# A change to a kernel

A Trainium2 kernel in raw Bass. Each change is traced through the code before it is run; then its result is given, and at the end why.

## The reference

~~~python
import numpy as np
import jax
import jax.numpy as jnp
def _softmax(x, axis=-1):
    return jax.nn.softmax(x, axis=axis)
def _gelu(x):
    return jax.nn.gelu(x, approximate=True)
def _silu(x):
    return jax.nn.silu(x)
def _sigmoid(x):
    return jax.nn.sigmoid(x)
def _layernorm(x, axis=-1, eps=1e-05):
    m = jnp.mean(x, axis=axis, keepdims=True)
    v = jnp.var(x, axis=axis, keepdims=True)
    return (x - m) / jnp.sqrt(v + eps)
def _scatter_add(tgt, idx, src, axis=0):
    return tgt.at[idx].add(src)
def _segment_sum(src, seg, n):
    return jax.ops.segment_sum(src, seg, n)
kernel_name = 'mk_seq_postln_d1_jaxref_r4_eec7fc'
def setup_inputs(seed: int=0):
    np.random.seed(seed)
    _w = jnp.asarray
    def _L0_attn_setup():
        import jax, jax.numpy as jnp
        import numpy as np
        B, T, C = (2, 512, 256)
        N_HEAD = 16
        HEAD_DIM = C // N_HEAD
        ATTN_MODE = 'local'
        LOCAL_ATTN_CTX = 64
        def build_mask(n, attn_mode, local_attn_ctx):
            i = jnp.arange(n)[:, None]
            j = jnp.arange(n)[None, :]
            causal = j <= i
            if attn_mode == 'all':
                return causal
            if attn_mode == 'local':
                return causal & (j >= i - local_attn_ctx)
            if attn_mode == 'strided':
                return causal & (j % local_attn_ctx == 0)
            raise ValueError(attn_mode)
        key = jax.random.key(seed)
        k1, k2, k3 = jax.random.split(key, 3)
        s = 0.02
        return {'x': jax.random.normal(k1, (B, T, C), dtype=jnp.float32), 'W_attn': jax.random.normal(k2, (C, 3 * C), dtype=jnp.float32) * s, 'b_attn': jnp.zeros((3 * C,), dtype=jnp.float32), 'W_proj': jax.random.normal(k3, (C, C), dtype=jnp.float32) * s, 'b_proj': jnp.zeros((C,), dtype=jnp.float32)}
    _L0_attn_in = _L0_attn_setup()
    def _L0_ffn_setup():
        import jax, jax.numpy as jnp
        import numpy as np
        LN_EPS = 1e-12
        key = jax.random.key(seed)
        ks = jax.random.split(key, 8)
        B, S, H, I, E = (4, 512, 256, 1024, 8)
        sH = 1.0 / np.sqrt(H)
        sI = 1.0 / np.sqrt(I)
        return {'hidden_states': jax.random.normal(ks[0], (B, S, H), dtype=jnp.float32), 'Wr': jax.random.uniform(ks[1], (E, H), jnp.float32, -sH, sH), 'W1': jax.random.uniform(ks[2], (E, H, I), jnp.float32, -sH, sH), 'b1': jax.random.uniform(ks[3], (E, I), jnp.float32, -sH, sH), 'Wo': jax.random.uniform(ks[4], (I, H), jnp.float32, -sI, sI), 'bo': jax.random.uniform(ks[5], (H,), jnp.float32, -sI, sI), 'gamma': jnp.ones((H,), jnp.float32), 'beta': jnp.zeros((H,), jnp.float32)}
    _L0_ffn_in = _L0_ffn_setup()
    _d = {'L0_attn_x': _L0_attn_in['x'], 'L0_attn_W_attn': _L0_attn_in['W_attn'], 'L0_attn_b_attn': _L0_attn_in['b_attn'], 'L0_attn_W_proj': _L0_attn_in['W_proj'], 'L0_attn_b_proj': _L0_attn_in['b_proj'], 'L0_ffn_Wr': _L0_ffn_in['Wr'], 'L0_ffn_W1': _L0_ffn_in['W1'], 'L0_ffn_b1': _L0_ffn_in['b1'], 'L0_ffn_Wo': _L0_ffn_in['Wo'], 'L0_ffn_bo': _L0_ffn_in['bo'], 'L0_ffn_gamma': _L0_ffn_in['gamma'], 'L0_ffn_beta': _L0_ffn_in['beta']}
    _x0 = _d['L0_attn_x']
    _d['L0_attn_x'] = jax.random.normal(jax.random.fold_in(jax.random.key(seed), 1), (2, 2048, 256), dtype=_x0.dtype)
    del _x0
    return _d
def reference(L0_attn_x, L0_attn_W_attn, L0_attn_b_attn, L0_attn_W_proj, L0_attn_b_proj, L0_ffn_Wr, L0_ffn_W1, L0_ffn_b1, L0_ffn_Wo, L0_ffn_bo, L0_ffn_gamma, L0_ffn_beta):
    def _L0_attn_ref(x, W_attn, b_attn, W_proj, b_proj):
        import jax, jax.numpy as jnp
        import numpy as np
        B, T, C = (2, 512, 256)
        N_HEAD = 16
        HEAD_DIM = C // N_HEAD
        ATTN_MODE = 'local'
        LOCAL_ATTN_CTX = 64
        def build_mask(n, attn_mode, local_attn_ctx):
            i = jnp.arange(n)[:, None]
            j = jnp.arange(n)[None, :]
            causal = j <= i
            if attn_mode == 'all':
                return causal
            if attn_mode == 'local':
                return causal & (j >= i - local_attn_ctx)
            if attn_mode == 'strided':
                return causal & (j % local_attn_ctx == 0)
            raise ValueError(attn_mode)
        b, t, c = x.shape
        qkv = x @ W_attn + b_attn
        q, k, v = jnp.split(qkv, 3, axis=-1)
        def heads(a):
            return a.reshape(b, t, N_HEAD, HEAD_DIM).transpose(0, 2, 1, 3)
        q, k, v = (heads(q), heads(k), heads(v))
        scale = 1.0 / np.sqrt(HEAD_DIM)
        scores = jnp.einsum('bhtd,bhsd->bhts', q, k) * scale
        mask = build_mask(t, ATTN_MODE, LOCAL_ATTN_CTX)
        scores = jnp.where(mask[None, None], scores, -jnp.inf)
        attn = jax.nn.softmax(scores, axis=-1)
        out = jnp.einsum('bhts,bhsd->bhtd', attn, v)
        out = out.transpose(0, 2, 1, 3).reshape(b, t, c)
        return out @ W_proj + b_proj
    def _L0_ffn_ref(hidden_states, Wr, W1, b1, Wo, bo, gamma, beta):
        import jax, jax.numpy as jnp
        import numpy as np
        LN_EPS = 1e-12
        B, S, H = hidden_states.shape
        E = Wr.shape[0]
        x = hidden_states.reshape(-1, H)
        router_logits = x @ Wr.T
        expert_idx = jnp.argmax(jax.nn.softmax(router_logits, axis=-1), axis=-1)
        inter = jnp.zeros((x.shape[0], W1.shape[2]), dtype=x.dtype)
        for e in range(E):
            mask = (expert_idx == e)[:, None].astype(x.dtype)
            inter = inter + mask * jax.nn.gelu(x @ W1[e] + b1[e], approximate=False)
        y = inter @ Wo + bo + x
        mu = jnp.mean(y, axis=-1, keepdims=True)
        var = jnp.mean(jnp.square(y - mu), axis=-1, keepdims=True)
        out = (y - mu) * jax.lax.rsqrt(var + LN_EPS) * gamma + beta
        return out.reshape(B, S, H)
    x = L0_attn_x
    x = _layernorm(x + _L0_attn_ref(x, L0_attn_W_attn, L0_attn_b_attn, L0_attn_W_proj, L0_attn_b_proj), axis=-1)
    x = _layernorm(x + _L0_ffn_ref(x, L0_ffn_Wr, L0_ffn_W1, L0_ffn_b1, L0_ffn_Wo, L0_ffn_bo, L0_ffn_gamma, L0_ffn_beta), axis=-1)
    return x
_drawn_inputs = setup_inputs
def setup_inputs(seed=0):
    import zlib
    import numpy as np
    out = dict(_drawn_inputs(seed))
    spreads = {'L0_attn_b_attn': (0.0, 0.1),
     'L0_attn_b_proj': (0.0, 0.1),
     'L0_ffn_gamma': (1.0, 0.2),
     'L0_ffn_beta': (0.0, 0.1)}
    factors = {'L0_attn_W_attn': 3.177, 'L0_ffn_b1': 8.0, 'L0_ffn_bo': 5.907}
    for name, (base, spread) in spreads.items():
        noise = np.random.default_rng([zlib.crc32(name.encode()), seed]).standard_normal(out[name].shape)
        drawn = base * np.exp(spread * noise) if base else spread * noise
        out[name] = jnp.asarray(drawn.astype(out[name].dtype))
    for name, factor in factors.items():
        out[name] = (out[name] * factor).astype(out[name].dtype)
    return out
~~~

## The kernel

This version passes the check below. Parts that the changes do not touch are left out, as marked.

~~~python
import concourse.bass as bass
from concourse import mybir
from contextlib import ExitStack
def attention_then_routed_ffn(
    nc: bass.Bass,
    x: bass.AP,
    w_attn: bass.AP,
    b_attn: bass.AP,
    w_proj: bass.AP,
    b_proj: bass.AP,
    w_router: bass.AP,
    w1: bass.AP,
# ... lines 13 to 18 left out
):
# ... lines 20 to 23 left out
    AX = mybir.AxisListType
    P = 128
    B, T, C = x.shape
    E, _, I = w1.shape
    N = B * T
    HEADS = 16
    HD = C // HEADS
    BLK = 64
    SCALE = float(HD) ** -0.5
    TILES = N // P
    SEQ = T // P
    CC = C // P
    PAIRS = HEADS // 2
    STRIPS = PAIRS // CC
    UNITS_T = CC * 2
    STACK = 3 * HD
    MROWS = STACK + BLK
    ALIGNED = 2 * STACK
    LEAD = 4
# ... lines 43 to 48 left out
    ENTRIES = TILES + 2 * MIXED
# ... lines 50 to 53 left out
    W_UP = 64.0
    W_DOWN = 1.0 / W_UP
    DEN = 1.0 / 256
    EPS_OUTER, EPS_FFN = 1e-5, 1e-12
    ONE, MASKED = 32768.0, -65504.0
    SHUT = -1e30
    ROW = C + 1
    NO_TOKEN = 1 << 20
    UNITS = E * CC
# ... lines 63 to 69 left out
    def wait(eng, sem, count):
        if not isinstance(count, int) or count > 0:
            eng.wait_ge(sem, count)
    ctx = ExitStack()
    with ctx:
        def sb(name, shape, dt):
            return ctx.enter_context(nc.sbuf_tensor(name, shape, dt))
        def sem(name):
            return ctx.enter_context(nc.semaphore(name))
# ... lines 79 to 81 left out
        wp = [sb(f"wp_{s}", [P, CC, C + E], f16) for s in ("hi", "lo")]
# ... lines 83 to 85 left out
        wp_in = w1s[1][:, UNITS - 5, :].bitcast(f32).rearrange("p (k c) -> p k c", c=C)
        wpT = w1s[1][:, UNITS - 6, :].bitcast(f32).rearrange("p (c r) -> p c r", c=CC)
        bvT, bpT = (w1s[1][:, UNITS - 7, n * 2 * C:(n + 1) * 2 * C].bitcast(f32).rearrange("p (k t) -> p k t", k=CC)
# ... lines 89 to 93 left out
        bp = sb("bp", [P, C], f32)
# ... lines 95 to 97 left out
        wr_in = sb("wr_in", [E, C], f32)
        wr_mean = sb("wr_mean", [E, 1], f32)
        lb = sb("lb", [P, E], f32)
        wrT = sb("wrT", [P, CC, E], f32)
        b1_in = sb("b1_in", [E * IC, P], f32)
        b1T = sb("b1T", [P, E * IC], f32)
        ident = sb("ident", [P, P], f32)
        ident_b = sb("ident_b", [P, P], bf16)
        shut = sb("shut", [1, P], bf16)
        sel = sb("sel", [P, 2 * UNITS_T, 32], f32)
        spread = sb("spread", [P, UNITS_T, P], f16)
        before = sb("before", [P, P], bf16)
        ones_b = sb("ones_b", [P, P], bf16)
        fill = sb("fill", [P, ROW], f32)
# ... lines 112 to 122 left out
        mx = [sb(f"mx{k}", [P, P - ALIGNED], bf16) for k in range(2)]
# ... lines 124 to 144 left out
        lx = sb("lx", [P, 4, E], f32)
# ... lines 146 to 180 left out
        base = sb("base", [1, ENTRIES], i32)
# ... lines 182 to 212 left out
        ps = ctx.enter_context(nc.psum_tensor("ps", [P, 8, 512], f32))
# ... lines 214 to 218 left out
        ps_v = ps[:, 1, 0:C + E]
        ps_s = [ps[:, k, :] for k in (2, 5, 2, 3)]
        ps_t = [ps[:, k, :] for k in (4, 5, 3, 7)]
        ps_num = ps[:, 6, 0:UNITS_T * BLK].rearrange("p (u q) -> p u q", u=UNITS_T)
        ps_den = ps[:, 6, 448:448 + BLK]
# ... lines 224 to 233 stand in the diff
        ps_sx = [ps[:, 6 + k, 0:CC * P].rearrange("p (k t) -> p k t", k=CC) for k in range(2)]
        qk_w_ld, v_w_ld, attn_w_ld = sem("qk_w_ld"), sem("v_w_ld"), sem("attn_w_ld")
        small_ld, ffn_w_ld = sem("small_ld"), sem("ffn_w_ld")
# ... lines 237 to 247 left out
        consts_done, consts_step, masks_done, zeros_done, less_step = sem("consts_done"), sem("consts_step"), sem("masks_done"), sem("zeros_done"), sem("less_step")
        ident_done, bqk_clear = sem("ident_done"), sem("bqk_clear")
        last_done = sem("last_done")
# ... lines 251 to 256 stand in the diff
        v_done, v_out = sem("v_done"), sem("v_out")
        s_done, mx_done, mxT_done, mxT_out = sem("s_done"), sem("mx_done"), sem("mxT_done"), sem("mxT_out")
# ... lines 259 to 264 left out
        lx_done, lg_done = sem("lx_done"), sem("lg_done")
# ... lines 266 to 283 left out
        QK_LOADS, ATTN_LOADS, SMALL_LOADS, FFN_LOADS = 2, 3, 2, 4
        QK_STORES, ROW_STORES = 6, 3
        N_CONSTS = 1
        def apart(eng):
            eng.wait_ge(attn_w_ld, 16 * ATTN_LOADS)
        def a_tile(t):
            return 0 <= t < TILES
        def upto(t):
            return min(t + 1, TILES)
        FIRST, LAST = -LEAD, TILES + 2
# ... lines 294 to 319 left out
        def _(sp):
# ... lines 321 to 427 left out
            for j in range(SLOT_TILES):
# ... lines 429 to 443 left out
                if 0 <= e < E:
                    at = sp.value_load(pad_at[0:1, e:e + 1], min_val=0, max_val=SLOTS - P)
                    sp.dma_start(slots[bass.ds(at, P), :], fill[:, :]).then_inc(pad_st, 16)
# ... lines 447 to 449 left out
        def _(pool):
            step = [0]
            def link(ins):
                step[0] += 1
                ins.then_inc(consts_step, 1)
                pool.wait_ge(consts_step, step[0])
            nc.gpsimd.memset(ones16[:, :], 1.0)
            link(nc.gpsimd.memset(ident[:, :], 0.0))
            nc.gpsimd.affine_select(out=ident[:, :], in_=ident[:, :], compare_op=ALU.not_equal, fill=1.0,
                                    base=0, pattern=[[-1, P]], channel_multiplier=1).then_inc(ident_done, 1)
# ... lines 460 to 462 left out
            for sign, base in ((1, STACK), (-1, BLK - STACK)):
                link(nc.gpsimd.affine_select(
                    out=mask_w.rearrange("p (t k) -> p t k", k=P), in_=mask_w.rearrange("p (t k) -> p t k", k=P),
                    compare_op=ALU.is_ge, fill=MASKED, base=base, pattern=[[0, 2], [sign, P]], channel_multiplier=-sign))
            link(nc.gpsimd.memset(ident_w, 0.0))
            link(nc.gpsimd.affine_select(
                out=ident_w.rearrange("p (t k) -> p t k", k=BLK), in_=ident_w.rearrange("p (t k) -> p t k", k=BLK),
# ... lines 470 to 475 stand in the diff
                link(nc.gpsimd.tensor_copy(
                    last_rows[:, b, :, :, :],
                    mask_w[ALIGNED:P, 0:P].unsqueeze(1).unsqueeze(1).broadcast_to([P - ALIGNED, STRIPS, CC, P])))
                link(nc.gpsimd.affine_select(
                    out=last_rows[:, b, :, :, :], in_=last_rows[:, b, :, :, :], compare_op=ALU.not_equal, fill=-ONE,
                    base=ALIGNED - MROWS - STRIPS * b, pattern=[[-1, STRIPS], [-2 * STRIPS, CC], [0, P]],
# ... lines 482 to 497 stand in the diff
            link(nc.gpsimd.affine_select(out=sel[:, :, :], in_=sel[:, :, :], compare_op=ALU.is_ge, fill=0.0,
                                         base=0, pattern=[[-4, 2 * UNITS_T], [1, 32]], channel_multiplier=0))
            link(nc.gpsimd.affine_select(out=sel[:, :, :], in_=sel[:, :, :], compare_op=ALU.is_ge, fill=0.0,
                                         base=3, pattern=[[4, 2 * UNITS_T], [-1, 32]], channel_multiplier=0))
            link(nc.gpsimd.memset(spread[:, :, :], 0.0))
            for u in range(UNITS_T):
                for part in range(2):
                    link(nc.gpsimd.affine_select(
                        out=spread[:, u, :].rearrange("p (i e d) -> p i e d", e=2, d=HD),
                        in_=spread[:, u, :].rearrange("p (i e d) -> p i e d", e=2, d=HD),
                        compare_op=ALU.not_equal, fill=W_DOWN * DEN, base=-8 * u - part,
                        pattern=[[-32, STRIPS], [-4, 2], [0, HD]], channel_multiplier=1))
# ... lines 510 to 513 left out
            link(nc.gpsimd.affine_select(out=before[:, :], in_=ones_b[:, :], compare_op=ALU.is_ge, fill=0.0,
                                         base=-1, pattern=[[1, P]], channel_multiplier=-1))
# ... lines 516 to 536 left out
            count_up(second[:, :].rearrange("p (t h) -> p t h", h=2), [[0, MIXED], [HALF, 2]]).then_inc(consts_done, 1)
            pool.wait_ge(consts_done, N_CONSTS)
# ... lines 539 to 543 left out
            pool.wait_ge(attn_w_ld, 16 * ATTN_LOADS)
# ... lines 545 to 620 left out
        def _(act):
            act.dma_start(wr_in[:, :], w_router).then_inc(small_ld, 16)
            act.dma_start(b1_in[:, :], b1.rearrange("e (k p) -> (e k) p", p=P)).then_inc(small_ld, 16)
            act.wait_ge(qk_w_ld, 16 * QK_LOADS)
            nc.scalar.activation(wa[0][:, :, 0:2 * C], wa_in[:, :, 0:2 * C], ACT.Copy, scale=W_UP).then_inc(whi_done, 1)
            act.wait_ge(bqk_clear, 1)
            nc.scalar.activation(bqk[0:1, :], bqk_in[:, :], ACT.Copy, scale=W_UP).then_inc(whi_done, 1)
            for it in range(FIRST, LAST + 1):
                def exps(step):
# ... lines 630 to 636 left out
                    nc.scalar.activation(probs[:, u, :, :, :], ps_t[step].rearrange("p (i e q) -> p i e q", i=STRIPS, e=2),
                                         ACT.Exp, scale=SCALE).then_inc(exp_done, 1)
                def maxima_rows(b):
                    q = qs[it // 2 % 2][ALIGNED:P, :, it % 2 * P + b * BLK:it % 2 * P + b * BLK + BLK]
                    nc.scalar.activation(q.rearrange("p (i h) n -> p i h n", i=STRIPS),
                                         ps_mx.rearrange("p e m n -> p (e m) n").unsqueeze(1)
                                         .broadcast_to([P - ALIGNED, STRIPS, 2 * CC, BLK]),
                                         ACT.Copy, scale=1.0 / ONE).then_inc(mxT_out, 1)
                new, sent = it + LEAD, it - 3
                for t in turned(it):
                    act.wait_ge(xT_done, t + 1)
                    wait(act, v_done, t - 3)
                    nc.scalar.activation(xT[t % 4][0][:, :, :], ps_x(t), ACT.Copy).then_inc(xh_done, 1)
# ... lines 650 to 661 left out
                if it == FIRST + 1:
                    act.wait_ge(v_w_ld, 16)
                    nc.scalar.activation(wa[0][:, :, 2 * C:3 * C], wa_in[:, :, 2 * C:3 * C], ACT.Copy, scale=W_UP)\
                        .then_inc(whi_done, 1)
                if it == FIRST + 2:
                    act.wait_ge(setupT_done, 1)
                    ps_wrT = ps[:, 1, 0:CC * E].rearrange("p (k e) -> p k e", k=CC)
# ... lines 669 to 679 stand in the diff
                        .then_inc(whi_done, 1)
                if a_tile(it + 1):
                    m = it + 1
                    act.wait_ge(v_done, m + 1)
                    if m == 0:
                        act.wait_ge(consts_done, N_CONSTS)
# ... lines 686 to 694 stand in the diff
                    maxima_rows(0)
                    maxima_rows(1)
                n = it - 1
                if a_tile(n):
                    act.wait_ge(rdenT_done, n + 1)
                    wait(act, att_done, n)
                    nc.scalar.activation(rdenT[:, :, :], ps_rden, ACT.Copy).then_inc(rdenT_out, 1)
# ... lines 702 to 709 left out
                if it == FIRST + 1:
                    act.wait_ge(last_done, 1)
                    for e, t in ((0, 0), (0, 1), (1, 0), (1, 1)):
                        last = nc.scalar.activation(window_rows(0, 0, e, t), last_rows[:, 0, :, :, :], ACT.Copy)
                    last.then_inc(window_done[0], 1)
                if cur:
                    exps(1)
# ... lines 717 to 722 stand in the diff
                    wait(act, h_done, 2 * j + 2)
                    nc.scalar.activation(sT[p][0][:, :, :], ps_sx[p], ACT.Copy).then_inc(sh_done, 1)
                if up:
# ... lines 726 to 730 left out
                    for half in range(2):
# ... lines 732 to 743 left out
                        nc.scalar.activation(h[1 - p][0][:, ics[0]:ics[-1] + 1, :],
                                             g[1 - p][:, ics[0]:ics[-1] + 1, :], ACT.Copy).then_inc(hh_done, 1)
# ... lines 746 to 749 left out
        def _(dve):
            dve.wait_ge(ident_done, 1)
            nc.vector.tensor_reduce(less[:, :], ident[:, 1:P:4], AX.X, ALU.add).then_inc(less_step, 1)
            dve.wait_ge(less_step, 1)
            nc.vector.tensor_scalar(less[:, :], less[:, :], -1.0, None, ALU.mult).then_inc(less_step, 1)
            dve.wait_ge(less_step, 2)
            nc.vector.memset(ks[0][0:ALIGNED, 0, :, 0:BLK], 0.0).then_inc(zeros_done, 1)
            dve.wait_ge(whi_done, 1)
            for k in range(CC):
# ... lines 759 to 770 stand in the diff
                        return
                    u = unit(step)[2]
                    dve.wait_ge(s_done, 4 * it + step + 1)
                    wait(dve, mxT_done, it - 1)
                    at = MROWS - ALIGNED + STRIPS * u
# ... lines 776 to 778 left out
                new, done, old = it + LEAD, it - 1, it - 2
                def router_x(m):
                    dve.wait_ge(v_out, m + 1)
                    wait(dve, lg_done, m - 3)
                    nc.vector.tensor_tensor(lx[:, m % 4, :], ps_v[:, C:C + E], lb[:, :], ALU.add).then_inc(lx_done, 1)
# ... lines 784 to 790 left out
                if a_tile(old):
# ... lines 792 to 794 left out
                    nc.vector.scalar_tensor_tensor(y[old % 2][:, :], ps_proj[:, 0:C], W_DOWN, xin[old % XRING],
                                                   ALU.mult, ALU.add).then_inc(y_done, 1)
                    dve.wait_ge(lx_done, old + 1)
                    wait(dve, is_top_done, old // 2)
                    nc.vector.tensor_tensor(logits[:, old % 2, :], ps_proj[:, C:C + E], lx[:, old % 4, :], ALU.add)\
                        .then_inc(lg_done, 1)
                if it == FIRST:
# ... lines 802 to 809 stand in the diff
                    wait(dve, rdenp_done, done)
                    nc.vector.reciprocal(rden[:, :], ps_den).then_inc(rden_done, 1)
                    dve.wait_ge(rden_done, done + 1)
                    nc.vector.tensor_copy(rden_hi[:, :], rden[:, :]).then_inc(rdenh_done, 1)
                    dve.wait_ge(rdenh_done, done + 1)
                    nc.vector.scalar_tensor_tensor(rden_parts[:, :], rden_hi[:, :], less[:, :], rden[:, :],
                                                   ALU.mult, ALU.add).then_inc(rdenp_done, 1)
                if a_tile(old):
                    dve.wait_ge(y_done, old + 1)
                    nc.vector.bn_stats(stats[:, :], y[old % 2][:, :]).then_inc(bn_done, 1)
                    apart(dve)
# ... lines 821 to 827 stand in the diff
                    dve.wait_ge(lg_done, old + 1)
                    wait(dve, is_top_done, pair)
                    nc.vector.tensor_reduce(top[:, :], logits[:, :, :], AX.X, ALU.max).then_inc(top_done, 1)
# ... lines 831 to 836 left out
                    nc.vector.tensor_tensor(pick[:, :, :], is_top[:, :, :], desc[:, :].unsqueeze(1).broadcast_to([P, 2, E]),
                                            ALU.mult).then_inc(pick_done, 1)
                    dve.wait_ge(pick_done, pair + 1)
                    nc.vector.tensor_reduce(first[:, :], pick[:, :, :], AX.X, ALU.max).then_inc(first_done, 1)
# ... lines 841 to 846 left out
                if a_tile(done):
                    piece, cols = done // 2, slice(done % 2 * I // 2, (done % 2 + 1) * I // 2)
                    dve.wait_ge(w1h_done, done + 1)
# ... lines 850 to 852 left out
                if a_tile(done):
                    dve.wait_ge(rdenT_out, done + 1)
                    wait(dve, al_done, done)
                    nc.vector.tensor_tensor(att[:, :, :], ps_num, rdenT[:, :, :], ALU.mult).then_inc(att_done, 1)
                if a_tile(old) and old % 2 == 1:
# ... lines 858 to 863 left out
                    nc.vector.tensor_tensor(placed[:, :, :], place[pair % 2][:, 0:2, :], onehot[:, 1:3, :], ALU.mult)\
                        .then_inc(placed_done, 1)
                    apart(dve)
                    dve.wait_ge(placed_done, pair + 1)
# ... lines 868 to 873 stand in the diff
                    hi, lo = (qk[new // 2 % 2][s][:, :, :, new % 2 * P:new % 2 * P + P].rearrange("p w m t -> p (w m) t")
                              for s in range(2))
                    nc.vector.scalar_tensor_tensor(lo, ps_qk(new).rearrange("p w m t -> p (w m) t"), W_DOWN, hi,
                                                   ALU.mult, ALU.subtract)\
                        .then_inc(qkl_done, 1)
                if it == FIRST + 1:
# ... lines 880 to 883 left out
                    dve.wait_ge(whi_done, 3)
# ... lines 885 to 887 left out
                    last.then_inc(wlo_done, 1)
                if it == FIRST + 2:
                    dve.wait_ge(setupT_out, 1)
                    nc.vector.scalar_tensor_tensor(wa[1][:, :, 3 * C:3 * C + E],
                                                   ps[:, 1, 0:CC * E].rearrange("p (k e) -> p k e", k=CC), W_UP,
                                                   wa[0][:, :, 3 * C:3 * C + E], ALU.mult, ALU.subtract).then_inc(wlo_done, 1)
# ... lines 894 to 913 stand in the diff
                                                   wo[0][:, wo_piece(it), :], ALU.mult, ALU.subtract).then_inc(wlo_done, 1)
            step = [0]
            def link(ins):
                step[0] += 1
                ins.then_inc(table_step, 1)
                dve.wait_ge(table_step, step[0])
# ... lines 920 to 952 left out
            nc.vector.tensor_copy(base[:, 0:TILES], base_f[:, 0:TILES]).then_inc(bases_known, 1)
# ... lines 954 to 961 left out
            nc.vector.tensor_copy(base[:, TILES:ENTRIES], base_f[:, TILES:ENTRIES]).then_inc(bases_known, 1)
            name_experts(past_t, TILES, ENTRIES)
            def body3(j, p, load, up, down, norm, emit):
# ... lines 965 to 984 left out
                if emit:
                    dve.wait_ge(rsb_done, j - 1)
                    wait(dve, out_st[p], 16 * ((j - 2) // 2))
                    nc.vector.tensor_scalar(fin[p], z, mv_b[:, 0:1], rs_b[:, :],
                                            ALU.subtract, ALU.mult).then_inc(fin_done, 1)
# ... lines 990 to 994 left out
                if norm:
# ... lines 996 to 1001 left out
                    nc.vector.scalar_tensor_tensor(ng, y2, mv_a[:, 0:1], gam[:, :],
                                                   ALU.subtract, ALU.mult).then_inc(ng_done, 1)
# ... lines 1004 to 1006 left out
                    nc.vector.scalar_tensor_tensor(z, ng, rs_a[:, :], xbe[1 - p],
                                                   ALU.mult, ALU.add).then_inc(z_done, 1)
# ... lines 1009 to 1018 left out
        def _(pe):
            mm = nc.tensor.matmul
# ... lines 1021 to 1031 left out
            for it in range(FIRST, LAST + 1):
                def scores(step):
# ... lines 1034 to 1038 left out
                        pe.wait_ge(stack_ld[pair % 2], 16 * (pair // 2 + 1 + window_loads(pair)))
                        wait(pe, mxT_out, 2 * it)
                    if step == 1:
# ... lines 1042 to 1047 stand in the diff
                    if step in (1, 3):
                        wait(pe, exp_done, 4 * (it - 1) + (2 if step == 1 else 3))
# ... lines 1050 to 1063 left out
                def scores_t(step):
# ... lines 1065 to 1067 left out
                    pe.wait_ge(mxT_out, 2 * it + b + 1)
                    if step == 0:
# ... lines 1070 to 1075 stand in the diff
                           ones_b[0:1, :].unsqueeze(1).broadcast_to([1, STRIPS, P]),
                           start=True, stop=False, skip_group_check=True)
# ... lines 1078 to 1083 left out
                done, old, new = it - 1, it - 2, it + LEAD
                def values(step):
# ... lines 1086 to 1088 left out
                    pe.wait_ge(exp_done, 4 * done + step + 1)
                    if step == 0:
                        pe.wait_ge(vtop_ld[done % 2], 16 * (done // 2 + 1))
# ... lines 1092 to 1097 stand in the diff
                            mm(ps_num[32 * i:32 * i + 32, u, :], v[:, STRIPS * c + i, HD * e:HD * e + 2 * HD],
                               probs[:, u, i, e, :], start=step + e == 0, stop=e == 1,
# ... lines 1100 to 1119 left out
                if a_tile(old):
                    pe.wait_ge(al_done, old + 1)
                    wait(pe, v_out, upto(it))
                    wait(pe, lx_done, upto(it))
                    wait(pe, place_done, old // 2)
                    if old == 0:
                        pe.wait_ge(wlo_done, 4)
                    product(ps_proj, [tuple(attT[s][:, 2 * c:2 * c + 2, :].rearrange("p b q -> p (b q)") for s in range(2))
                                      for c in range(CC)],
                            [(wp[0][:, c, :], wp[1][:, c, :]) for c in range(CC)]).then_inc(proj_done, 1)
# ... lines 1130 to 1133 left out
                if a_tile(it + 1):
                    m = it + 1
# ... lines 1136 to 1143 stand in the diff
                        last = nc.tensor.transpose(ps_mx[:, :, m, :], mx[it % 2][:, :], ident_b[:, :])
                    last.then_inc(mxT_done, 1)
                def queries_keys(ms):
                    if not a_tile(new):
                        return
                    if ms[0] == 0:
                        pe.wait_ge(xl_done, new + 1)
                        if it == FIRST:
                            pe.wait_ge(wlo_done, 1)
# ... lines 1153 to 1155 left out
                    for m in ms:
# ... lines 1157 to 1162 left out
                        last = mm(dst, bqk[:, cols], ones16[:, :], start=False, stop=True)
                    if ms[-1] == 2 * CC - 1:
                        last.then_inc(qk_done, 1)
                queries_keys((0, 1, 2))
                if a_tile(done):
                    pe.wait_ge(rdenp_done, done + 1)
                    pe.wait_ge(exp_done, 4 * done + 4)
                    for u in range(UNITS_T):
                        for i in range(STRIPS):
                            r = slice(32 * i, 32 * i + 32)
                            last = mm(ps_rden[r, u, :], spread[:, u, r], rden_parts[:, :], start=True, stop=True,
# ... lines 1174 to 1176 left out
                if it == FIRST:
                    pe.wait_ge(small_ld, 16 * SMALL_LOADS)
                    pe.wait_ge(centre_step, 3)
                    for k in range(CC):
                        nc.tensor.transpose(ps[:, 1, k * E:(k + 1) * E], wr_in[:, k * P:(k + 1) * P], ident[0:E, 0:E])
                    nc.tensor.transpose(ps[:, 1, P:P + E * IC], b1_in[:, :], ident[0:E * IC, 0:E * IC])\
                        .then_inc(setupT_done, 1)
                if it == FIRST + 2:
                    pe.wait_ge(attn_w_ld, 16 * ATTN_LOADS)
                    for c in range(CC):
                        for k in range(CC):
                            nc.tensor.transpose(ps_wpT[:, c, k * P:(k + 1) * P], wp_in[:, k, c * P:(c + 1) * P], ident[:, :])
# ... lines 1189 to 1210 stand in the diff
                if a_tile(old) and old % 2 == 1:
                    pe.wait_ge(onehot_done, old // 2 + 1)
                    pe.wait_ge(v_out, upto(it + 1))
                    pe.wait_ge(lx_done, upto(it + 1))
                    both = ps_rank[:, 0:2, :].rearrange("p a e -> p (a e)")
                    mm(both, before[:, :], onehot[:, 1:3, :].rearrange("p a e -> p (a e)"), start=True, stop=False)
                    mm(both, ones_b[:, :], onehot[:, 0:2, :].rearrange("p a e -> p (a e)"), start=False, stop=True)
                    mm(ps_rank[:, 2, :], ones_b[:, :], onehot[:, 1, :], start=True, stop=False)
# ... lines 1219 to 1224 stand in the diff
                    pe.wait_ge(xa_ld[p], 16 * landed(j + 2))
                    wait(pe, sl_done, j + 1)
                    for k in range(CC):
                        last = nc.tensor.transpose(ps_sx[p][:, k, :], xa[p][:, k * P:(k + 1) * P], ident[:, :])
# ... lines 1229 to 1271 left out
            pe.wait_ge(wlo_done, 3 + WO_PIECES)
# ... lines 1273 to 1294 left out
~~~

## The check

Each version is built for the chip and then run in the instruction-level simulator with its race detector on. The run must end, and the outputs must be finite and agree with the reference within bounds. A version can fail by a data race, a semaphore race, a deadlock, NaN or inf, wrong values, a read of memory that it has not written, or a refusal by the build. The simulator fills memory that was never written with NaN and refuses most reads of bytes that still belong to an earlier tile.

## Change 1, to the kernel above

~~~diff
--- before.py
+++ after.py
@@ -224,10 +224,10 @@
         ps_rden = ps[:, 7, 0:UNITS_T * BLK].rearrange("p (u q) -> p u q", u=UNITS_T)
         ps_rank = ps[:, 1, 320:320 + 3 * E].rearrange("p (a e) -> p a e", a=3)
         ps_wpT = ps[:, 2, :].rearrange("p (c r) -> p c r", c=CC)
-        ps_bT = [ps[:, b, 0:C].rearrange("p (k t) -> p k t", k=CC) for b in (3, 2)]
-        ps_bp = ps[:, 3, C:2 * C]
-        ps_wr = ps[:, 7, 320:320 + CC * E].rearrange("p (k e) -> p k e", k=CC)
-        ps_lb = ps[:, 7, 384:384 + E]
+        ps_bT = [ps[:, b, 0:C].rearrange("p (k t) -> p k t", k=CC) for b in (3, 6)]
+        ps_bp = ps[:, 6, C:2 * C]
+        ps_wr = ps[:, 7, 0:CC * E].rearrange("p (k e) -> p k e", k=CC)
+        ps_lb = ps[:, 6, C:C + E]
         ps_mx = ps[0:P - ALIGNED, 2, 0:P].bitcast(bf16).rearrange("p (e m n) -> p e m n", e=2, m=CC)
         ps_h = [ps[:, 2 * k:2 * k + 2, :] for k in range(2)]
         ps_y = [ps[:, 4 + k, 0:C] for k in range(2)]
@@ -251,6 +251,7 @@
         window_done = [sem(f"window_done{k}") for k in range(2)]
         whi_done, wlo_done, bqkl_done = sem("whi_done"), sem("wlo_done"), sem("bqkl_done")
         centre_step, turned_out, bias_done, lb_done = sem("centre_step"), sem("turned_out"), sem("bias_done"), sem("lb_done")
+        ext_done = sem("ext_done")
         setupT_done, setupT_out = sem("setupT_done"), sem("setupT_out")
         xT_done, xh_done, xl_done = sem("xT_done"), sem("xh_done"), sem("xl_done")
         qk_done, qkh_done, qkl_done = sem("qk_done"), sem("qkh_done"), sem("qkl_done")
@@ -470,6 +471,17 @@
                 compare_op=ALU.not_equal, fill=ONE, base=0, pattern=[[0, 4], [-1, BLK]], channel_multiplier=1))
             nc.gpsimd.memset(zero[:, :], 0.0).then_inc(masks_done, 1)
             pool.wait_ge(masks_done, 1)
+            link(nc.gpsimd.tensor_copy(ident_b[:, :], ident[:, :]))
+            link(nc.gpsimd.memset(shut[:, :], 0.0))
+            link(nc.gpsimd.memset(shut[:, 0:BLK], SHUT))
+            for k in range(2):
+                link(nc.gpsimd.memset(mx[k][:, :], 0.0))
+                for e in range(2):
+                    r = slice(BLK * e, BLK * e + BLK)
+                    link(nc.gpsimd.affine_select(
+                        out=mx[k][r, 0:MROWS - ALIGNED], in_=mx[k][r, 0:MROWS - ALIGNED], compare_op=ALU.not_equal,
+                        fill=ONE * ONE, base=STACK - ALIGNED, pattern=[[-1, MROWS - ALIGNED]], channel_multiplier=1))
+            pool.wait_ge(wlo_done, 1)
             link(nc.gpsimd.affine_select(out=mask_w[ALIGNED:P, 0:P], in_=mask_w[ALIGNED:P, 0:P], compare_op=ALU.is_ge,
                                          fill=0.0, base=MROWS - ALIGNED - 1, pattern=[[0, P]], channel_multiplier=-1))
             for b in range(2):
@@ -482,16 +494,6 @@
                     channel_multiplier=1))
             nc.gpsimd.memset(zero[:, :], 0.0).then_inc(last_done, 1)
             pool.wait_ge(last_done, 1)
-            link(nc.gpsimd.tensor_copy(ident_b[:, :], ident[:, :]))
-            link(nc.gpsimd.memset(shut[:, :], 0.0))
-            link(nc.gpsimd.memset(shut[:, 0:BLK], SHUT))
-            for k in range(2):
-                link(nc.gpsimd.memset(mx[k][:, :], 0.0))
-                for e in range(2):
-                    r = slice(BLK * e, BLK * e + BLK)
-                    link(nc.gpsimd.affine_select(
-                        out=mx[k][r, 0:MROWS - ALIGNED], in_=mx[k][r, 0:MROWS - ALIGNED], compare_op=ALU.not_equal,
-                        fill=ONE * ONE, base=STACK - ALIGNED, pattern=[[-1, MROWS - ALIGNED]], channel_multiplier=1))
             link(nc.gpsimd.memset(fill[:, :], 0.0))
             link(nc.gpsimd.memset(fill[:, C:ROW], float(NO_TOKEN)))
             link(nc.gpsimd.memset(sel[:, :, :], DEN))
@@ -669,11 +671,6 @@
                     nc.scalar.activation(wa[0][:, :, 3 * C:3 * C + E], ps_wrT, ACT.Copy, scale=W_UP)
                     nc.scalar.activation(wrT[:, :, :], ps_wrT, ACT.Copy)
                     nc.scalar.activation(b1T[:, :], ps[:, 1, P:P + E * IC], ACT.Copy).then_inc(setupT_out, 1)
-                if it == FIRST + 3:
-                    act.wait_ge(setupT_done, 3)
-                    nc.scalar.activation(wp[0][:, :, C:C + E], ps_wr, ACT.Copy, scale=W_UP)
-                    act.wait_ge(attn_w_ld, 16 * ATTN_LOADS)
-                    nc.scalar.activation(wp[0][:, :, 0:C], wp_in, ACT.Copy, scale=W_UP).then_inc(whi_done, 1)
                 if wo_piece(it):
                     act.wait_ge(ffn_w_ld, 16 * FFN_LOADS)
                     nc.scalar.activation(wo[0][:, wo_piece(it), :], wo_in[:, wo_piece(it), :], ACT.Copy, scale=W_UP)\
@@ -686,9 +683,14 @@
                     wait(act, pv_done, 4 * (m - VRING) + 4)
                     wait(act, vtop_ld[m % 2], 16 * ((m - VRING) // 2 + 1))
                     wait(act, vlow_ld[(m + 1) % 2], 16 * ((m - VRING) // 2 + 1))
+                    if m == 0:
+                        nc.scalar.activation(lx[:, 0, :], ps_v[:, C:C + E], ACT.Copy)
                     nc.scalar.activation(
                         v_odd[m % VRING][:, :, :].rearrange("p s (e d) -> p s e d", d=HD)[:, :, 0:3:2, :],
                         ps_v[:, 0:C].rearrange("p (s e d) -> p s e d", e=2, d=HD), ACT.Copy).then_inc(v_out, 1)
+                if it == 0:
+                    act.wait_ge(setupT_done, 3)
+                    nc.scalar.activation(wp[0][:, :, C:C + E], ps_wr, ACT.Copy, scale=W_UP).then_inc(ext_done, 1)
                 cur = a_tile(it)
                 if cur:
                     act.wait_ge(mxT_done, it + 1)
@@ -717,6 +719,9 @@
                 if cur:
                     exps(2)
                     exps(3)
+                if it == 0:
+                    act.wait_ge(attn_w_ld, 16 * ATTN_LOADS)
+                    nc.scalar.activation(wp[0][:, :, 0:C], wp_in, ACT.Copy, scale=W_UP).then_inc(whi_done, 1)
             def body3(j, p, load, up, down, norm, emit):
                 if load:
                     act.wait_ge(sT_done, j + 3)
@@ -759,12 +764,6 @@
                 last = nc.vector.scalar_tensor_tensor(wa[1][:, k, 0:2 * C], wa_in[:, k, 0:2 * C], W_UP, wa[0][:, k, 0:2 * C],
                                                       ALU.mult, ALU.subtract)
             last.then_inc(wlo_done, 1)
-            dve.wait_ge(small_ld, 16 * SMALL_LOADS)
-            nc.vector.tensor_reduce(wr_mean[:, :], wr_in[:, :], AX.X, ALU.add).then_inc(centre_step, 1)
-            dve.wait_ge(centre_step, 1)
-            nc.vector.tensor_scalar(wr_mean[:, :], wr_mean[:, :], 1.0 / C, None, ALU.mult).then_inc(centre_step, 1)
-            dve.wait_ge(centre_step, 2)
-            nc.vector.tensor_scalar(wr_in[:, :], wr_in[:, :], wr_mean[:, :], None, ALU.subtract).then_inc(centre_step, 1)
             for it in range(FIRST, LAST + 1):
                 def maxima(step):
                     if not a_tile(it):
@@ -802,8 +801,24 @@
                     dve.wait_ge(whi_done, 2)
                     nc.vector.scalar_tensor_tensor(bqk[32:33, :], bqk_in[:, :], W_UP, bqk[0:1, :],
                                                    ALU.mult, ALU.subtract).then_inc(bqkl_done, 1)
+                    dve.wait_ge(small_ld, 16 * SMALL_LOADS)
+                    nc.vector.tensor_reduce(wr_mean[:, :], wr_in[:, :], AX.X, ALU.add).then_inc(centre_step, 1)
+                    dve.wait_ge(centre_step, 1)
+                    nc.vector.tensor_scalar(wr_mean[:, :], wr_mean[:, :], 1.0 / C, None, ALU.mult).then_inc(centre_step, 1)
+                    dve.wait_ge(centre_step, 2)
+                    nc.vector.tensor_scalar(wr_in[:, :], wr_in[:, :], wr_mean[:, :], None, ALU.subtract).then_inc(centre_step, 1)
+                if it == 1:
+                    dve.wait_ge(whi_done, 4)
+                    nc.vector.scalar_tensor_tensor(wp[1][:, :, 0:C], wp_in, W_UP, wp[0][:, :, 0:C],
+                                                   ALU.mult, ALU.subtract).then_inc(wlo_done, 1)
                 maxima(2)
                 maxima(3)
+                if it == 0:
+                    dve.wait_ge(setupT_done, 3)
+                    nc.vector.tensor_tensor(bp[:, :], ps_bp, bp[:, :], ALU.add).then_inc(bias_done, 1)
+                    dve.wait_ge(ext_done, 1)
+                    nc.vector.scalar_tensor_tensor(wp[1][:, :, C:C + E], ps_wr, W_UP, wp[0][:, :, C:C + E],
+                                                   ALU.mult, ALU.subtract).then_inc(ext_done, 1)
                 if a_tile(done):
                     dve.wait_ge(pv_done, 4 * done + 4)
                     wait(dve, rdenT_done, done)
@@ -821,7 +836,7 @@
                     dve.wait_ge(bn_done, old + 1)
                     wait(dve, rstd_done, old)
                     nc.vector.bn_aggr(meanvar[:, :], stats[:, :]).then_inc(mv_done, 1)
-                if a_tile(it + 1) and it + 1 > 0:
+                if a_tile(it + 1) and it + 1 > 1:
                     router_x(it + 1)
                 pair = old // 2
                 if a_tile(old) and old % 2 == 1:
@@ -868,6 +883,9 @@
                     for k in range(2):
                         wait(dve, disp_st[k], 16 * (pair - 1))
                     nc.vector.tensor_reduce(slot_of[pair % 2][:, :], placed[:, :, :], AX.X, ALU.max).then_inc(slot_done, 1)
+                if it == 0:
+                    dve.wait_ge(setupT_done, 4)
+                    nc.vector.tensor_copy(bpT, ps_bT[1]).then_inc(turned_out, 1)
                 if a_tile(new):
                     dve.wait_ge(qkh_done, new + 1)
                     wait(dve, qk_st[new // 2 % 2], 16 * QK_STORES * (new // 4))
@@ -894,20 +912,13 @@
                     dve.wait_ge(setupT_done, 2)
                     nc.vector.tensor_copy(wpT, ps_wpT)
                     nc.vector.tensor_copy(bvT, ps_bT[0]).then_inc(turned_out, 1)
-                if it == FIRST + 3:
-                    dve.wait_ge(setupT_done, 3)
-                    nc.vector.tensor_tensor(bp[:, :], ps_bp, bp[:, :], ALU.add).then_inc(bias_done, 1)
-                    dve.wait_ge(whi_done, 4)
-                    nc.vector.scalar_tensor_tensor(wp[1][:, :, C:C + E], ps_wr, W_UP, wp[0][:, :, C:C + E],
-                                                   ALU.mult, ALU.subtract)
-                    nc.vector.scalar_tensor_tensor(wp[1][:, :, 0:C], wp_in, W_UP, wp[0][:, :, 0:C],
-                                                   ALU.mult, ALU.subtract).then_inc(wlo_done, 1)
-                    dve.wait_ge(setupT_done, 4)
-                    nc.vector.tensor_copy(bpT, ps_bT[1]).then_inc(turned_out, 1)
+                if it == 0:
                     dve.wait_ge(setupT_done, 5)
                     nc.vector.tensor_scalar(lb[:, :], ps_lb, W_UP, None, ALU.mult).then_inc(lb_done, 1)
                     dve.wait_ge(lb_done, 1)
-                    router_x(0)
+                    dve.wait_ge(v_out, 1)
+                    nc.vector.tensor_tensor(lx[:, 0, :], lx[:, 0, :], lb[:, :], ALU.add).then_inc(lx_done, 1)
+                    router_x(1)
                 if wo_piece(it):
                     dve.wait_ge(whi_done, 5 + it - WO_AT)
                     nc.vector.scalar_tensor_tensor(wo[1][:, wo_piece(it), :], wo_in[:, wo_piece(it), :], W_UP,
@@ -1042,6 +1053,9 @@
                         pe.wait_ge(chunk_ld[pair % 2], 16 * window_loads(pair))
                     if step == 2:
                         pe.wait_ge(second_ld[pair % 2], 16 * (pair // 2 + 1))
+                    if it == step == 0:
+                        pe.wait_ge(consts_done, N_CONSTS)
+                        pe.wait_ge(turned_out, 1)
                     if it in (0, 2) and step == 0:
                         pe.wait_ge(rows_st[it // 2], 16 * ROW_STORES)
                         pe.wait_ge(window_done[it // 2], 2)
@@ -1070,6 +1084,8 @@
                         wait(pe, exp_done, 4 * (it - 1) + 1)
                     if step == 3:
                         wait(pe, rdenT_out, done + 1)
+                        if it == 0:
+                            pe.wait_ge(ext_done, 2)
                     first = first_block(it, b)
                     if first:
                         mm(ps_t[step].rearrange("p (i q) -> p i q", i=STRIPS), shut[:, :],
@@ -1092,6 +1108,8 @@
                         if done > 0:
                             pe.wait_ge(vlow_ld[done % 2], 16 * ((done + 1) // 2))
                         wait(pe, att_done, done)
+                        if done == 0:
+                            pe.wait_ge(lb_done, 1)
                     v = (v_odd if b else v_even)[done % VRING]
                     for e in range(2):
                         for i in range(STRIPS):
@@ -1136,8 +1154,19 @@
                     if m == 0:
                         pe.wait_ge(wlo_done, 3)
                     wait(pe, lg_done, old + 1)
+                    wait(pe, v_out, m)
+                    if m > 1:
+                        pe.wait_ge(lx_done, m)
                     product(ps_v, [(xT[m % 4][0][:, k, :], xT[m % 4][1][:, k, :]) for k in range(CC)],
                             [(wa[0][:, k, 2 * C:3 * C + E], wa[1][:, k, 2 * C:3 * C + E]) for k in range(CC)]).then_inc(v_done, 1)
+                if it == 0:
+                    pe.wait_ge(setupT_out, 1)
+                    for k in range(CC):
+                        for c in range(CC):
+                            mm(ps_wr[:, k, :], wpT[:, c, k * P:(k + 1) * P], wrT[:, c, :], start=c == 0, stop=c == CC - 1)
+                    for k in range(CC):
+                        last = mm(ps_bp, bvT[:, k, :], wp_in[:, k, :], start=k == 0, stop=k == CC - 1)
+                    last.then_inc(setupT_done, 1)
                 if a_tile(it):
                     pe.wait_ge(mx_done, 4 * it + 4)
                     for m in range(CC):
@@ -1189,22 +1218,10 @@
                     for k in range(CC):
                         last = nc.tensor.transpose(ps_bT[0][:, k, :], bv[:, k * P:(k + 1) * P], ident[:, :])
                     last.then_inc(setupT_done, 1)
-                if it == FIRST + 3:
-                    pe.wait_ge(turned_out, 1)
-                    pe.wait_ge(setupT_out, 1)
-                    for k in range(CC):
-                        for c in range(CC):
-                            mm(ps_wr[:, k, :], wpT[:, c, k * P:(k + 1) * P], wrT[:, c, :], start=c == 0, stop=c == CC - 1)
-                    for k in range(CC):
-                        last = mm(ps_bp, bvT[:, k, :], wp_in[:, k, :], start=k == 0, stop=k == CC - 1)
-                    last.then_inc(setupT_done, 1)
+                if it == 0:
                     pe.wait_ge(bias_done, 1)
                     for k in range(CC):
                         last = nc.tensor.transpose(ps_bT[1][:, k, :], bp[:, k * P:(k + 1) * P], ident[:, :])
-                    last.then_inc(setupT_done, 1)
-                    pe.wait_ge(turned_out, 2)
-                    for k in range(CC):
-                        last = mm(ps_lb, bpT[:, k, :], wrT[:, k, :], start=k == 0, stop=k == CC - 1)
                     last.then_inc(setupT_done, 1)
                 scores_t(0)
                 scores_t(1)
@@ -1219,6 +1236,11 @@
                     mm(ps_rank[:, 2, :], ones_b[:, :], onehot[:, 2, :], start=False, stop=True).then_inc(rank_done, 1)
                 scores_t(2)
                 scores_t(3)
+                if it == 0:
+                    pe.wait_ge(turned_out, 2)
+                    for k in range(CC):
+                        last = mm(ps_lb, bpT[:, k, :], wrT[:, k, :], start=k == 0, stop=k == CC - 1)
+                    last.then_inc(setupT_done, 1)
             TURNS, AHEAD = 17, 3
             def body3(j, p, load, up, down, norm, emit):
                 if load:
~~~

### Trace

**Step 1. The hunks.**
- PSUM names: `ps_bT[1]` goes from bank 2 to bank 6 columns 0:256. `ps_bp` goes from bank 3 to bank 6 columns 256:512, `ps_lb` from bank 7 to bank 6 columns 256:264, and `ps_wr` to bank 7 columns 0:16.
- New semaphore `ext_done`.
- Pool: `ident_b`, `shut` and `mx` fills move ahead of the `last_rows` work, which gains `pool.wait_ge(wlo_done, 1)`.
- ACT: the `FIRST + 3` block goes. Added are a copy to `lx[:, 0, :]` at m 0, the `wp[0]` extension at it 0, and the `wp[0]` main part at the end of it 0.
- DVE: centring of `wr_in` moves into it FIRST. Bias, extension low part, `bpT`, `lb` and `lx` move to it 0, and the `wp[1]` main part to it 1. `router_x` in its usual place starts at tile 2.
- PE: new waits in `scores`, `scores_t`, `values` and the V product. The setup matmuls move from it -1 to it 0, split over three places.

**Step 2. Pool's new wait.** Does `pool.wait_ge(wlo_done, 1)` close a cycle? `wlo_done` 1 comes from DVE before its loop, after `ident_done`, `less_step` and `whi_done` 1. Pool raises `ident_done` earlier, and ACT raises `whi_done` 1 before its loop after `qk_w_ld`. ACT needs `last_done` only at FIRST+1. No cycle on printed lines.

**Step 3. Moved constants.** `mx` is memset by Pool and written by DVE maxima. Is that ordered? `maxima` waits `s_done` 4·it+step+1. PE's `scores(0)` at it 0 waits `consts_done`, and `consts_done` follows every `link` of these moved fills. `ident_b` and `shut` are read by PE after the same wait. Ordered.

**Step 4. Centring.** DVE at FIRST waits `whi_done` 2, then `small_ld`, then runs `centre_step` 1, 2, 3, each waited before the next dependent read. PE waits `centre_step` 3 at FIRST before transposing `wr_in`. ACT's `whi_done` 2 needs `qk_w_ld` and `bqk_clear`. The three instructions stand before `maxima(2)` and the query/key low part, neither of which PE needs before that wait on a printed line.

**Step 5. Bank 2 and 3 handover.** `ps_wpT` (bank 2) and `ps_bT[0]` (bank 3) are written at FIRST+2 and read by DVE at FIRST+2, ending in `turned_out` 1. `scores(0)` writes bank 2 (`ps_s` banks 2, 5, 2, 3). The new `pe.wait_ge(turned_out, 1)` stands in `if it == step == 0`, so the first score writes follow both copies. The same wait orders `wpT` and `bvT` before the setup matmuls, as `scores(0)` stands ahead of them on PE.

**Step 6. Bank 7.** At it 0 PE writes `ps_wr`, then `ps_bp`, whose last matmul gives `setupT_done` 3. ACT waits 3, reads `ps_wr`, gives `ext_done` 1. DVE waits 3, reads `ps_bp`, waits `ext_done` 1, reads `ps_wr`, gives `ext_done` 2. So ACT and DVE do not read bank 7 together. The next printed PE write there is `scores_t(3)` (`ps_t[3]`, bank 7), which waits `ext_done` 2. `ps_rden` starts at it 1. The Trainium skill's PSUM page makes any two-engine overlap in one bank and quadrant a collision; the pairs named are separated.

**Step 7. Bank 6.** Writers and readers alternate:
- PE writes `ps_bp` and gives `setupT_done` 3. DVE adds and gives `bias_done` 1.
- PE waits `bias_done` 1 and transposes into `ps_bT[1]`, giving 4. DVE copies to `bpT` and gives `turned_out` 2.
- PE waits `turned_out` 2 and writes `ps_lb`, giving 5. DVE reads it and gives `lb_done` 1.
- `values(0)` with done 0 waits `lb_done` 1 before `ps_num`.

`ps_lb` overwrites columns of `ps_bp` already read. The start flag clears bits over the whole bank, but no group is open. The `ps_wr` groups in bank 7 finish k by k, c 0 then 1; `ps_bp` and `ps_lb` in bank 6 are each one group over k. The banks of `ps_x` and `ps_qk` are in left-out lines, so a clash with bank 6 at it 0 cannot be shown. In steady state `ps_num` and `ps_den` fill columns 0:256 and 448:512 there, leaving 192 free, too few for either 256- or 512-column tile.

**Step 8. Deadlock at it 0.** PE order: scores, V product m 1, setup to 3, mx transposes, queries and keys, bias transposes, `scores_t` 0 to 3, `ps_lb`. DVE order: maxima 0 to 3, bias, extension low, `bpT`, query/key low of tile 4, `lb`, `lx`. ACT order: V evacuation of m 1, extension, `maxima_rows`, exps, `wp[0]`.
- PE's `mx_done` 4 needs maxima(3), ahead of bias on DVE.
- ACT blocks on `setupT_done` 3 before `maxima_rows(0)`. PE gives 3 before needing `mxT_out`.
- `scores_t(3)` needs `ext_done` 2, which needs only 3 and ACT's extension.
- DVE's `setupT_done` 4 needs PE past queries and keys; DVE's `qkh_done` 5 needs `qk_done` 5, earlier on PE than `ps_lb`.
- `ps_lb` needs `turned_out` 2, given before that DVE wait.

No cycle. Whether Pool waits on `bias_done` in left-out lines is not visible.

**Step 9. The router term.** At it -1, m 0, ACT copies `ps_v[:, C:C + E]` to `lx[:, 0, :]`, and its next instruction gives `v_out` 1. The ScalarE queue is strict FIFO per the Trainium skill's PSUM page, so that later increment covers the copy. DVE waits `v_out` 1 and `lb_done` 1, adds in place, gives `lx_done` 1, and `router_x(1)` waits `v_out` 2 and gives 2.

Does PE overwrite `ps_v` early? m 1 waits `v_out` 1, enough since DVE no longer reads tile 0. m 2 (it 1) waits `v_out` 2 and `lx_done` 2, given at it 0. m 3 (it 2) waits `lx_done` 3, from `router_x(2)` at DVE it 1, as `it + 1 > 1` holds. The last, m = TILES-1 at it = TILES-2, waits TILES-1, given at DVE it = TILES-3. Counts agree, and each tile is done once. The value is still ps_v + lb.

**Step 10. `wp`.** ACT writes the main part of `wp[0]` at the end of it 0 and gives `whi_done` 4; DVE at it 1 waits 4, writes `wp[1]`, gives `wlo_done` 4. PE's projection at it 2 (old 0) waits `wlo_done` 4. The extension columns are covered by `ext_done` 2, waited by PE at it 0. `wp_in` is `w1s[1]` unit UNITS-5 = 11 and is reached by piece done // 2 at done 22, far later.

Could a `wo` piece give the fourth count? DVE waits `5 + it - WO_AT`, so the first piece must follow `wp`, which holds when WO_AT is above 1. `WO_AT` is left out. `3 + WO_PIECES` at the tail is unchanged, and the total number of increments is unchanged.

**Step 11. Semaphore uniqueness.** `ext_done` has ACT's first increment, then DVE's, which follows DVE's wait for 1. `turned_out` and `lb_done` have only DVE, and `setupT_done` only PE, in order. No wait can be met by another increment.

**Step 12. Weighing.** No fault closes on the printed lines. The riskiest new access is the reuse of bank 6 between setup and `ps_num`, closed by `pe.wait_ge(lb_done, 1)` in `values(0)`. Next is `ps_wr` in bank 7, closed by `pe.wait_ge(ext_done, 2)`. Left-out residues are the banks of `ps_x` and `ps_qk`, `WO_AT`, and Pool's use of `bias_done`. The forecast is a pass.

Verdict before the run: it passes the check (chance of passing: 74 in 100).

### Result

The version passed the check. It also gave the right result on a Trainium2 chip.

## Why change 1 passed

A near version produced NaN or inf:

~~~text
NonfiniteError: wp_hi has 1008 nonfinite elements, 49.21875%
~~~

From that version to this one:

~~~diff
--- before.py
+++ after.py
@@ -252,4 +252,5 @@
         whi_done, wlo_done, bqkl_done = sem("whi_done"), sem("wlo_done"), sem("bqkl_done")
         centre_step, turned_out, bias_done, lb_done = sem("centre_step"), sem("turned_out"), sem("bias_done"), sem("lb_done")
+        ext_done = sem("ext_done")
         setupT_done, setupT_out = sem("setupT_done"), sem("setupT_out")
         xT_done, xh_done, xl_done = sem("xT_done"), sem("xh_done"), sem("xl_done")
@@ -688,4 +689,7 @@
                         v_odd[m % VRING][:, :, :].rearrange("p s (e d) -> p s e d", d=HD)[:, :, 0:3:2, :],
                         ps_v[:, 0:C].rearrange("p (s e d) -> p s e d", e=2, d=HD), ACT.Copy).then_inc(v_out, 1)
+                if it == 0:
+                    act.wait_ge(setupT_done, 3)
+                    nc.scalar.activation(wp[0][:, :, C:C + E], ps_wr, ACT.Copy, scale=W_UP).then_inc(ext_done, 1)
                 cur = a_tile(it)
                 if cur:
@@ -717,6 +721,4 @@
                     exps(3)
                 if it == 0:
-                    act.wait_ge(setupT_done, 3)
-                    nc.scalar.activation(wp[0][:, :, C:C + E], ps_wr, ACT.Copy, scale=W_UP)
                     act.wait_ge(attn_w_ld, 16 * ATTN_LOADS)
                     nc.scalar.activation(wp[0][:, :, 0:C], wp_in, ACT.Copy, scale=W_UP).then_inc(whi_done, 1)
@@ -808,6 +810,4 @@
                 if it == 1:
                     dve.wait_ge(whi_done, 4)
-                    nc.vector.scalar_tensor_tensor(wp[1][:, :, C:C + E], ps_wr, W_UP, wp[0][:, :, C:C + E],
-                                                   ALU.mult, ALU.subtract)
                     nc.vector.scalar_tensor_tensor(wp[1][:, :, 0:C], wp_in, W_UP, wp[0][:, :, 0:C],
                                                    ALU.mult, ALU.subtract).then_inc(wlo_done, 1)
@@ -817,4 +817,7 @@
                     dve.wait_ge(setupT_done, 3)
                     nc.vector.tensor_tensor(bp[:, :], ps_bp, bp[:, :], ALU.add).then_inc(bias_done, 1)
+                    dve.wait_ge(ext_done, 1)
+                    nc.vector.scalar_tensor_tensor(wp[1][:, :, C:C + E], ps_wr, W_UP, wp[0][:, :, C:C + E],
+                                                   ALU.mult, ALU.subtract).then_inc(ext_done, 1)
                 if a_tile(done):
                     dve.wait_ge(pv_done, 4 * done + 4)
@@ -1082,4 +1085,6 @@
                     if step == 3:
                         wait(pe, rdenT_out, done + 1)
+                        if it == 0:
+                            pe.wait_ge(ext_done, 2)
                     first = first_block(it, b)
                     if first:
@@ -1191,6 +1196,4 @@
                 if a_tile(done):
                     pe.wait_ge(rdenp_done, done + 1)
-                    if done == 0:
-                        pe.wait_ge(wlo_done, 4)
                     pe.wait_ge(exp_done, 4 * done + 4)
                     for u in range(UNITS_T):
~~~

The easiest break was the first 16 columns of PSUM bank 7. `ps_wr` is computed there at it 0, and `ps_t[3]` is all of bank 7, written by `scores_t(3)` later in the same iteration. Two readers must finish first: ACT filling `wp[0][:, :, C:C + E]`, then DVE forming the low part. `act.wait_ge(setupT_done, 3)` stands before `maxima_rows`, DVE gives `ext_done` 2 after both reads, and PE's `pe.wait_ge(ext_done, 2)` in step 3 holds the overwrite.

The near version had no such wait. ACT read `ps_wr` only after `exps(3)`, hence after the score tile that `exps(3)` consumes had been written to bank 7; DVE read it at it 1. The message names `wp_hi` with 1008 nonfinite elements, 49.21875%, which is 1008 of 2048. The extension is 128 × 2 × 8 = 2048 elements, so the read fits exactly. Likely masked score values, scaled by `W_UP` into f16, overflowed: `mask_w` leaves keys q to q + 64 of 128 open to query q, so 63 rows are masked in each of the 16 query columns, and 63 × 16 is 1008. A block with `SHUT` on its first 64 keys would give more. Its `wlo_done` wait at `done == 0` came one iteration too late to protect those columns.

The rule is from the code: shared PSUM columns must be consumed before their next writer.

The trace in hindsight. The forecast was right. Step 6 decided it, tracing `setupT_done` 3, `ext_done` 1 and 2 and the wait before `scores_t(3)`; the near version broke exactly there. Step 12 ranked bank 6 as riskier and bank 7 next; the near run shows bank 7 failing, and bank 6 without its wait was not run. One bound that is true but looser than needed, step 10: "holds when WO_AT is above 1". ACT writes a piece at it 1 only after `wp[0]` is finished at it 0, so 1 is enough. Step 10's "done 22" rests on left-out lines using `piece`. Step 9's FIFO-to-completion link is an inference. The pass settles the open doubts for the simulator: the `ps_x` and `ps_qk` banks, `WO_AT`, and Pool's use of `bias_done`; the chip run gave a right result.

To carry over. When setup results move into a PSUM bank that the main loop also uses, check that every reader on every engine finishes before the loop's first write to that bank and quadrant, and that the writer waits on the last of them.
